# A change to a kernel

A Trainium2 kernel in Tile. Each change is traced through the code before it is run; then its result is given, and at the end why.

## The inputs

From the reference program:

~~~python
kernel_name = 'mk_gnn_ffn_d1_gnn_r8_61dbb5'
~~~

The reference program's inputs, by name, type and shape:

~~~text
x: float32 [1250, 512]
src: int32 [41250]
dst: int32 [41250]
L0_gnn_W1: float32 [128, 512]
L0_gnn_b1: float32 [128]
L0_gnn_W2: float32 [64, 128]
L0_gnn_b2: float32 [64]
L0_gnn_Wd1: float32 [128, 64]
L0_gnn_bd1: float32 [128]
L0_gnn_Wd2: float32 [256, 128]
L0_gnn_bd2: float32 [256]
L0_gnn_Wd3: float32 [512, 256]
L0_gnn_bd3: float32 [512]
L0_ffn_expert_weights: float32 [512, 2]
L0_ffn_expert_indices: int32 [512, 2]
L0_ffn_w1: float32 [8, 512, 256]
L0_ffn_w2: float32 [8, 256, 512]
~~~

## The kernel

This version passes the check below. Parts that the changes do not touch are left out, as marked.

~~~python
from contextlib import ExitStack
import concourse.bass as bass
import concourse.tile as tile
from concourse import mybir
from concourse.masks import make_identity
from concourse._compat import with_exitstack
F32 = mybir.dt.float32
F16 = mybir.dt.float16
BF16 = mybir.dt.bfloat16
U16 = mybir.dt.uint16
I32 = mybir.dt.int32
AF = mybir.ActivationFunctionType
OP = mybir.AluOpType
P = 128
LN_EPS = 1e-5
def kernel_body(tc, *args):
    nc = tc.nc
    with tc.tile_pool(name="flag", bufs=1) as pool:
        flag = pool.tile([1, 1], I32, name="flag")
        sorted_path(tc, flag, *args)
        missed = nc.values_load(flag[0:1, 0:1], min_val=0, max_val=1)
        with tc.If(missed == 1):
            general_path(tc, *args)
GN = 6
SL = 256
WIN = 896
GB = 8
# ... lines 28 to 35 stand in the diff
    tc: tile.TileContext,
    flag: bass.AP,
    x: bass.AP,
    src: bass.AP,
    dst: bass.AP,
    W1T: bass.AP,
# ... lines 42 to 50 left out
    ew: bass.AP,
    ei: bass.AP,
    w1: bass.AP,
    w2: bass.AP,
    out: bass.AP,
):
    nc = tc.nc
    N, D = x.shape
    E = src.shape[0]
    HID = W1T.shape[1]
    LAT = W2T.shape[1]
    D1 = Wd1T.shape[1]
    D2 = Wd2T.shape[1]
    NT = (N + P - 1) // P
    KD = D // P
    K2 = D2 // P
    TOK, TOPK = ew.shape
    TT = TOK // P
    NE, _, FF = w1.shape
    KF = FF // P
    assert HID == P and D1 == P and D == 512 and TOK == 512 and 2 * LAT == P
    NG = (N + GN - 1) // GN
    LASTG = (NG - 1) // SG * SG
    CG = (NG + 1) // 2
# ... lines 75 to 81 stand in the diff
    chunks = [(c, min(512, N - c)) for c in range(0, N, 512)]
# ... lines 83 to 92 stand in the diff
    wring = ctx.enter_context(tc.tile_pool(name="wring", bufs=WAHEAD))
    work = ctx.enter_context(tc.tile_pool(name="work", bufs=2))
    dram = ctx.enter_context(tc.tile_pool(name="dram", bufs=1, space=bass.MemoryType.DRAM))
    held = ctx.enter_context(tc.tile_pool(name="held", bufs=len(chunks), space=bass.MemoryType.PSUM))
    graph_only = ctx.enter_context(ExitStack())
    graph = graph_only.enter_context(tc.tile_pool(name="graph", bufs=1))
    ohp = graph_only.enter_context(tc.tile_pool(name="ohp", bufs=3))
    accs = graph_only.enter_context(tc.tile_pool(name="accs", bufs=2, space=bass.MemoryType.PSUM))
    mixed = graph_only.enter_context(tc.tile_pool(name="mixed", bufs=3, space=bass.MemoryType.PSUM))
    def held_bank(name):
        return held.tile([P, 512], F32, tag="held", name=name)
    def bank(name):
        return mixed.tile([P, 512], F32, tag="mixed", name=name)
    slope = (GN * E) // N
    half = WIN // 2
    last = E - WIN
    win = graph.tile([CG, 2, WIN], I32)
    rest = []
    for c in range(2):
# ... lines 112 to 114 left out
        cuts = sorted({0, lo, hi, inner[-1] + 1, CG})
        for a, b in zip(cuts[:-1], cuts[1:]):
            step = starts[a + 1] - starts[a] if b - a > 1 else 0
            assert all(starts[p] == starts[a] + step * (p - a) for p in range(a, b))
            piece = (
                win[a:b, c, :],
                bass.AP(tensor=dst.tensor, offset=dst.offset + starts[a], ap=[[step, b - a], [1, WIN]]),
# ... lines 122 to 124 left out
            else:
                rest.append(piece)
    for to, of in rest:
        nc.scalar.dma_start(out=to, in_=of)
    xs = big.tile([P, NT, D], F32)
    W1s = const.tile([P, KD, HID], F32)
    SOON = 5
    def load_x(t, q):
        q.dma_start(out=xs[: rows(t), t, :], in_=x[t * P : t * P + rows(t)])
    for t in range(SOON):
# ... lines 135 to 140 stand in the diff
    )
    iota_m = const.tile([P, P], F16)
    nc.gpsimd.iota(
        iota_m, pattern=[[1, P]], base=0, channel_multiplier=0, allow_small_or_imprecise_dtypes=True
    )
    iota_n = const.tile([P, GN, NT], F16)
    nc.gpsimd.iota(
        iota_n,
        pattern=[[TW, GN], [1, NT]],
# ... lines 150 to 157 left out
    nc.vector.tensor_scalar(node0, gi, float(GN), None, op0=OP.mult)
    first = const.tile([CG, 2], F32)
    nc.vector.tensor_scalar(first, gi, float(slope), float(half), op0=OP.mult, op1=OP.subtract)
    nc.vector.tensor_scalar(first, first, 0.0, float(last), op0=OP.max, op1=OP.min)
    lead = const.tile([CG, 2, 2], F32)
    nc.vector.tensor_scalar(lead[:, 0, :], gi, -float(GN), None, op0=OP.mult)
    nc.vector.tensor_scalar(lead[:, 1, :], gi, -float(GN * TW), None, op0=OP.mult)
# ... lines 165 to 168 left out
    eps = const.tile([P, 1], F32)
    nc.vector.memset(eps, LN_EPS)
    warm = const.tile([P, 1], F32)
    nc.scalar.activation(warm, eps, AF.Sqrt)
# ... lines 173 to 181 left out
    h2 = graph.tile([P, NT, LAT], F32)
    if NF < NT:
        edge = rows(NF) // 32 * 32
# ... lines 185 to 190 left out
    lates = [graph.tile([P, SG, NK], F16, name=f"on1_{i}") for i in range(3)]
    for late in lates:
        nc.vector.memset(late, 0.0)
    iota_d = graph.tile([P, 2, HT * CG, GN], F16)
    for c in range(2):
        nc.vector.tensor_copy(
            iota_d[:, c], iota_m[:, :GN].unsqueeze(1).broadcast_to([P, HT * CG, GN])
        )
    nc.vector.memset(iota_d[:, 0, CG:, :LATE], -1.0)
    nc.vector.memset(iota_d[:, 1, CG:LASTG, :LATE], -1.0)
    less = const.tile([CG, 2], F32)
    begin = const.tile([CG, 2], I32)
    sg = graph.tile([CG, 2, SL], I32)
    dg = graph.tile([CG, 2, SL], I32)
    winh = win.bitcast(U16).rearrange("p c (w two) -> p c w two", two=2)
    for c in range(2):
        junk = graph.tile([CG, WIN], F16, tag="junk", name=f"junk{c}")
        nc.vector.tensor_scalar(
# ... lines 209 to 213 left out
            op1=OP.add,
            accum_out=less[:, c : c + 1],
        )
        nc.vector.tensor_scalar(
            begin[:, c : c + 1],
            less[:, c : c + 1],
            first[:, c : c + 1],
            float(E - SL),
            op0=OP.add,
            op1=OP.min,
        )
        for a, to in ((dst, dg), (src, sg)):
            nc.gpsimd.indirect_dma_start(
                out=to[:, c, :],
                out_offset=None,
                in_=a.rearrange("(o e) -> o e", o=1),
                in_offset=bass.IndirectOffsetOnAxis(ap=begin[:, c : c + 1], axis=1),
            )
    PER = 512 // HID
    products = [held_bank(f"ph{j}") for j in range((NT + PER - 1) // PER)]
    def statistics(t):
        r = rows(t)
# ... lines 236 to 240 left out
    def center(t):
        r = rows(t)
        centered[t] = work.tile([P, D], F32, tag="xc", name=f"xc{t}")
# ... lines 244 to 246 left out
    def turned(t):
        r = rows(t)
# ... lines 249 to 251 left out
        pt = bank(f"pt{t}").rearrange("p (k r) -> p k r", k=KD)
        for k in range(KD):
            nc.tensor.transpose(pt[:, k, :r], xc[:r, k * P : (k + 1) * P], ident[:r, :r])
        xTs[t] = work.tile([P, KD, P], F32, tag="xT", name=f"xT{t}")
        nc.scalar.copy(xTs[t][:, :, :r], pt[:, :, :r])
    def product(t):
        r = rows(t)
        xT = xTs.pop(t)
        to = products[t // PER][:r, (t % PER) * HID : (t % PER + 1) * HID]
        for k in range(KD):
            nc.tensor.matmul(to, xT[:, k, :r], W1s[:, k, :], start=(k == 0), stop=(k == KD - 1))
# ... lines 263 to 265 left out
    def keys(c):
# ... lines 267 to 271 left out
        nc.scalar.activation(
            scaled, dg[:, c, :], AF.Identity, bias=lead[:, 1, c : c + 1], scale=float(TW)
# ... lines 274 to 290 left out
    def turn_keys(c, key_m, key_n, key_d):
        for key, to, name, copy in (
            (key_m, keys_m, "m", nc.scalar.copy),
            (key_n, keys_n, "n", nc.scalar.copy if c else nc.vector.tensor_copy),
            (key_d, keys_d, "d", nc.scalar.copy),
        ):
# ... lines 297 to 306 left out
            if name == "d":
                copy(to[:, c], view.unsqueeze(2).broadcast_to([P, HT * CG, 2]))
            else:
                view = view.rearrange("p (h g) -> p g h", h=HT)
                copy(to[:, c * CG : (c + 1) * CG], view.unsqueeze(3).broadcast_to([P, CG, HT, 4]))
    line = dram.tile([NT * P], F32, name="line")
    drow = big.tile([P, N], F32)
    rrow = win.rearrange("p c w -> p (c w)").bitcast(F32)[0:1, :N]
    ohd = graph.tile([P, HT, 2 * CG, GN], F16)
    def degree_rows(c):
        nc.vector.tensor_tensor(
# ... lines 318 to 321 left out
            .unsqueeze(3)
            .broadcast_to([P, HT, CG, GN // 2, 2]),
            op=OP.is_equal,
        )
    nodes = ohd.rearrange("p h g i -> p h (g i)")
    def degree_sums():
        pd = bank("pd")
        for t in range(NT):
            r = rows(t)
# ... lines 331 to 338 left out
        for r, ts in ((P, slice(0, NF)), (rows(NT - 1), slice(NF, NT))):
            nc.scalar.activation(root[:r, ts], pd[:r, ts], AF.Sqrt, bias=ones[:r])
        for r, ts in ((P, slice(0, NF)), (rows(NT - 1), slice(NF, NT))):
            nc.scalar.copy(deg[:r, ts], pd[:r, ts])
    def degree_row():
        for c, w in chunks:
            pr = bank(f"pr{c}")
# ... lines 346 to 350 left out
    def degree_inverse():
# ... lines 352 to 354 left out
        nc.sync.dma_start(
            out=drow, in_=bass.AP(tensor=line.tensor, offset=line.offset, ap=[[0, P], [1, N]])
# ... lines 357 to 359 left out
    def cut(h, parts, name):
        r, n = h.shape[0], h.free_size()
        low = work.tile([P, 512], F32, tag="low32", name=f"low{name}")[:r, :n]
        low = low.rearrange("p (a b) -> p a b", b=h.shape[2])
        nc.scalar.copy(parts[0], h)
        def middle():
            nc.vector.tensor_sub(low, h, parts[0])
            nc.scalar.copy(parts[1], low)
            cuts.append((slot[0], lambda: nc.vector.tensor_sub(parts[2], low, parts[1])))
        cuts.append((slot[0], middle))
    def cut_on():
        ready = [c for c in cuts if c[0] < slot[0]][:2]
        for c in ready:
# ... lines 373 to 379 left out
    def deviations(a, b):
        nc.scalar.activation(sd[:, a:b], mv[:, a:b, 1], AF.Sqrt, bias=eps)
    def scales(a, b):
        nc.vector.reciprocal(scale[:, a:b], sd[:, a:b])
        nc.vector.scalar_tensor_tensor(
            scale[:, a:b], scale[:, a:b], -1.0, dcol[:, a:b], op0=OP.mult, op1=OP.mult
        )
    def scaled_parts(j):
        ts = range(j * PER, min(NT, (j + 1) * PER))
        for t in ts:
            r = rows(t)
            nc.scalar.mul(
                hs[:r, t, :],
                products[j][:r, (t - ts[0]) * HID : (t - ts[0] + 1) * HID],
                scale[:r, t : t + 1],
            )
        s = slice(ts[0], ts[-1] + 1)
        cut(hs[:, s, :], [q[:, s, :] for q in hp], f"h{j}")
    T = big.tile([P, NT, NG * GN], BF16)
    supers = [(g, min(SG, NG - g)) for g in range(0, NG, SG)]
    def onehot(to, iota, key):
        n = iota.shape[1]
        j = key.shape[1]
        nc.vector.tensor_tensor(
            to.rearrange("p j (a f) -> p j a f", f=4),
            iota.rearrange("p (a f) -> p a f", f=4).unsqueeze(1).broadcast_to([P, j, n // 4, 4]),
            key.unsqueeze(2).broadcast_to([P, j, n // 4, 4]),
            op=OP.is_equal,
        )
    def source_rows(g0, ng):
        om = ohp.tile([P, SG * HT, P], F16, tag="om", name=f"om{g0}")
# ... lines 411 to 413 left out
    def target_rows(g0, ng):
        on0 = ohp.tile([P, SG, NK], F16, tag="on0", name=f"on0_{g0}")
        onehot(on0[:, :ng], iota_n, keys_n[:, g0 : g0 + ng, 0, :])
        on1 = lates[g0 // SG % len(lates)]
        n0 = LATE * NT if g0 < LASTG else 0
        onehot(on1[:, :ng, n0:], iota_n[:, n0:], keys_n[:, g0 : g0 + ng, 1, :])
        return on0, on1
    def count(g0, ng, oh, at):
        om, on0, on1 = oh
        acc = accs.tile([P, 512], F32, tag="acc", name=f"acc{g0}")
        for g in range(ng):
            n0 = g * NK
            nc.tensor.matmul(
                acc[:, n0 : n0 + NK], om[:, (at + g) * HT, :], on0[:, at + g, :], start=True, stop=False
            )
            nc.tensor.matmul(
                acc[:, n0 : n0 + NK],
                om[:, (at + g) * HT + 1, :],
                on1[:, at + g, :],
# ... lines 433 to 435 left out
        nc.scalar.copy(
            T[:, :, g0 * GN : (g0 + ng) * GN],
            acc[:, : ng * NK].rearrange("p (d t) -> p t d", t=NT),
        )
    pieces = []
    def fill(n):
        for _ in range(min(n, len(pieces))):
            pieces.pop(0)()
# ... lines 444 to 450 stand in the diff
        loops = []
        if hi > lo:
            loop = identb[:r, lo - t * P : hi - t * P]
            loops = [(s, m, loop, lo - c, hi - c) for s, m in stationaries]
# ... lines 455 to 461 stand in the diff
                stop=stop and i == len(order) - 1,
            )
    def first_layer(c, w):
        box = {}
        def part(t):
            if t == 0:
                box["ps"] = bank(f"l1_{c}")
                nc.tensor.matmul(
                    box["ps"][:, :w], b1r, rrow[:, c : c + w], start=True, stop=False
                )
            spread(box["ps"], c, w, t, [(q, HID) for q in hp], False, t == NT - 1)
        def finish():
            nc.scalar.activation(h1T[:, c : c + w], box["ps"][:, :w], AF.Relu)
        def second():
            p2 = bank(f"p2_{c}")
            ts = range(c // P, (c + w + P - 1) // P)
            for t in ts:
                r = rows(t)
                j = (t - ts[0]) * LAT
                nc.tensor.matmul(
                    p2[:r, j : j + LAT], h1T[:, t * P : t * P + r], W2s, start=True, stop=True
                )
            for t in ts:
                r = rows(t)
                j = (t - ts[0]) * LAT
                nc.scalar.mul(h2[:r, t, :], p2[:r, j : j + LAT], dcol2[:r, t : t + 1])
            s = slice(ts[0], ts[-1] + 1)
            cut(h2[:, s, :], [h2hm[:, s, :LAT], h2hm[:, s, LAT:], h2lo[:, s, :]], f"g{c}")
        pieces.extend([lambda t=t: part(t) for t in range(NT)])
        pieces.append(finish)
        pieces.append(second)
    sums = {}
    def second_parts(c, w, ts, thick):
        def part(t):
# ... lines 496 to 517 stand in the diff
    center(1)
    first_keys = keys(0)
    turned(0)
    turned(1)
    product(0)
    product(1)
# ... lines 524 to 533 left out
    W2s = const.tile([P, LAT], F32)
    nc.sync.dma_start(out=W2s, in_=W2T)
    Wd1s = const.tile([P, D1], F32)
    for k in range(2):
        nc.sync.dma_start(out=Wd1s[k * LAT : (k + 1) * LAT, :], in_=Wd1T)
# ... lines 539 to 543 left out
    nc.sync.dma_start(out=b1r, in_=b1.rearrange("(o f) -> o f", o=1))
    b2s = column(b2, LAT, "b2s")
    bd1s = column(bd1, D1, "bd1s")
    bd2s = [column(bd2[k * P : (k + 1) * P], P, f"bd2s{k}") for k in range(K2)]
    nc.sync.dma_start(out=Wd2s, in_=Wd2T)
    nc.sync.dma_start(out=Wd3s, in_=Wd3T.rearrange("(k p) f -> p k f", p=P))
# ... lines 550 to 557 stand in the diff
    bias1 = const.tile([P, 1], F32)
    def latent_bias():
        pb = bank("pb")
        nc.tensor.matmul(pb[:, 0:1], Wd1s[:LAT], b2s, start=True, stop=True)
        nc.scalar.activation(bias1, pb[:, 0:1], AF.Identity, bias=bd1s)
    BL = TT * TOPK
    oh = const.tile([P, BL, NE], F16)
    upto = const.tile([P, BL + 1, NE], F16)
    tri = const.tile([P, P], F16)
    every = const.tile([P, P], F16)
    ids = const.tile([P, BL], F32)
    info = const.tile([P, BL, 5], BF16)
    ranks = const.tile([P, BL, NE], F32)
# ... lines 571 to 581 stand in the diff
        pool.affine_select(
            out=tri,
            in_=tri,
            pattern=[[1, P]],
            compare_op=OP.is_gt,
            fill=0.0,
            base=0,
            channel_multiplier=-1,
        )
        pool.memset(every, 1.0)
        pool.memset(upto[:, 0, :], 0.0)
        pool.iota(
            row, pattern=[[0, 1]], base=0, channel_multiplier=1, allow_small_or_imprecise_dtypes=True
        )
        e = const.tile([P, TT, TOPK], F32, name="e")
        diff = const.tile([P, TT], F32, name="diff")
        share = const.tile([P, TT, TOPK], F32, name="share")
        a = const.tile([P, TT], F32, name="wa")
        b = const.tile([P, TT], F32, name="wb")
        pool.tensor_copy(e, eis)
        pool.tensor_sub(diff, e[:, :, 0], e[:, :, 1])
        pair = ids.rearrange("p (t k) -> p t k", k=TOPK)
# ... lines 604 to 611 stand in the diff
        for k in range(TOPK):
# ... lines 613 to 621 stand in the diff
            )
        run = oh
        for i, step in enumerate((1, 2, 4)):
            to = upto[:, 1:] if step == 4 else const.tile([P, BL, NE], F16, name=f"run{i}")
            pool.tensor_copy(to[:, :step], run[:, :step])
            pool.tensor_add(to[:, step:], run[:, step:], run[:, : BL - step])
            run = to
        base = const.tile([P, BL], F32, name="base")
        pool.iota(
            base,
            pattern=[[P, TT], [0, TOPK]],
            base=-TOK,
# ... lines 634 to 637 left out
        pool.tensor_copy(info[:, :, 1], row.broadcast_to([P, BL]))
        left = share.rearrange("p t k -> p (t k)")
# ... lines 640 to 643 left out
    def router_ranks():
        pr = bank("pr")[:, : BL * NE]
        nc.tensor.matmul(
            pr, every, upto[:, :BL].rearrange("p b e -> p (b e)"), start=True, stop=False
        )
        nc.tensor.matmul(pr, tri, oh.rearrange("p b e -> p (b e)"), start=False, stop=True)
        nc.scalar.copy(ranks, pr.rearrange("p (b e) -> p b e", e=NE))
    def router_places():
        pool.tensor_mul(ranks, ranks, oh)
        n = NE
        while n > 1:
            n //= 2
            pool.tensor_add(ranks[:, :, :n], ranks[:, :, :n], ranks[:, :, n : 2 * n])
        rank = ranks[:, :, 0]
        def new(name):
# ... lines 659 to 675 stand in the diff
        chunks_of = chunk.rearrange("p (t k) -> p t k", k=TOPK)
        pool.tensor_sub(refused[:, BL:], chunks_of[:, :, 0], chunks_of[:, :, 1])
        pool.tensor_single_scalar(refused[:, BL:], refused[:, BL:], 0.0, op=OP.is_equal)
        none = new("none")
        pool.tensor_single_scalar(none, refused[:, :BL], float(ST), op=OP.mult)
        pool.tensor_add(chunk, chunk, none)
        pool.tensor_single_scalar(none[:, :TT], refused[:, BL:], float(2 * ST), op=OP.mult)
        pool.tensor_add(chunks_of[:, :, 1], chunks_of[:, :, 1], none[:, :TT])
        in_chunk = const.tile([P, BL, ST], BF16, name="in_chunk")
        for b in range(BL):
            pool.tensor_scalar(
                at_row[:, b, :], iota_m, at[:, b : b + 1], None, op0=OP.is_equal
            )
            pool.tensor_scalar(
                in_chunk[:, b, :], iota_m[:, :ST], chunk[:, b : b + 1], None, op0=OP.is_equal
            )
        pool.tensor_tensor(
            parts,
            in_chunk.unsqueeze(2).broadcast_to([P, BL, 5, ST]),
            info.unsqueeze(3).broadcast_to([P, BL, 5, ST]),
# ... lines 696 to 723 stand in the diff
    plan = {
        (0, 0): both(product, 3) + [lambda: turn_keys(1, *late_keys)],
        (0, 2): both(statistics, 5),
        (0, 1): both(turned, 4, 5),
        (0, 3): both(statistics, 6) + both(degree_rows, 0, 1),
        (1, 0): both(product, 4) + [degree_sums] + both(turned, 6),
        (1, 2): [degree_inverse] + both(statistics, 7),
        (1, 1): [lambda: deviations(0, SPLIT)] + both(product, 5) + both(turned, 7),
        (1, 3): both(statistics, 8) + [lambda: scales(0, SPLIT), weights],
        (2, 0): both(product, 6) + both(turned, 8) + both(scaled_parts, 0),
        (2, 2): both(statistics, 9),
        (2, 1): [lambda: deviations(SPLIT, NT)] + both(product, 7) + both(turned, 9),
        (2, 3): [lambda: scales(SPLIT, NT)],
        (3, 0): both(product, 8) + both(scaled_parts, 1),
# ... lines 738 to 744 stand in the diff
    for k, (g0, ng) in enumerate(supers):
        om, on0, on1 = made.pop(k)
        for at in range(0, SG, GB):
            if k + 1 < len(supers):
                if at == 0:
                    ahead = (source_rows(*supers[k + 1]),)
                else:
                    made[k + 1] = (*ahead, *target_rows(*supers[k + 1]))
            if at < ng:
                count(g0 + at, min(GB, ng - at), (om, on0, on1), at)
# ... lines 755 to 766 stand in the diff
    def add_last_bias(t):
        r = rows(t)
        nc.vector.tensor_add(xs[:r, t, :], xs[:r, t, :], bd3s[:r])
    for t in range(TT):
        add_last_bias(t)
    begun = done // P
    half = TT + 2
    fill(len(pieces))
    first_layer(done, N - done)
    last = pieces.pop()
    def thick(c, ts):
        return second_parts(*c, ts, thick=True)
    def thin(c, ts):
        return second_parts(*c, ts, thick=False)
    pieces.extend(thick(c0, range(half)) + thin(c0, range(half)))
    pieces.append(last)
    pieces.extend(thick(c0, range(half, begun)) + thin(c0, range(half, begun)))
    pieces.extend(thick(c1, range(begun)))
    while pieces:
        fill(1)
        cut_on()
    while cuts:
        cut_on()
    pieces.extend(thin(c0, range(begun, NT)) + thick(c0, range(begun, NT)))
# ... lines 791 to 798 stand in the diff
    )
    def bank(name):
        return psum.tile([P, 512], F32, tag="ps", name=name)
    z, y1, y2 = {}, {}, {}
    def latent(c, w):
        z[c] = work.tile([P, 512], F32, tag="z", name=f"z{c}")
        nc.vector.tensor_mul(z[c][:, :w], sums[c][:, :w], drow[:, c : c + w])
    def decode1(c, w):
        p1 = bank(f"pd1_{c}")
# ... lines 808 to 810 left out
    def decode2(c, w):
        y2[c] = post.tile([P, K2, 512], F32, tag=f"y2_{c}", name=f"y2_{c}")
        for k in range(K2):
            p2 = bank(f"pd2_{c}_{k}")
# ... lines 815 to 818 left out
    def decode3(c, t):
        r = rows(t)
        p3 = bank(f"pd3_{t}")
# ... lines 822 to 831 left out
    x2 = post.tile([P, TT, D], F32)
    mv2 = post.tile([P, TT, 2], F32)
    sd2 = post.tile([P, TT], F32)
    rs2 = post.tile([P, TT], F32)
    x2d = dram.tile([TOK + 1, D], F32, name="x2d")
    zeros = post.tile([1, D], F32)
    pool.memset(zeros, 0.0)
    nc.sync.dma_start(out=x2d[TOK : TOK + 1, :], in_=zeros)
    xg = {}
    def second_stats(t):
# ... lines 842 to 844 left out
        nc.scalar.activation(sd2[:, t : t + 1], mv2[:, t, 1:2], AF.Sqrt, bias=eps)
    def second_norm(t):
        nc.vector.reciprocal(rs2[:, t : t + 1], sd2[:, t : t + 1])
        nc.vector.tensor_scalar(
# ... lines 849 to 853 left out
            op1=OP.mult,
        )
        nc.sync.dma_start(out=x2d[t * P : (t + 1) * P, :], in_=x2[:, t, :])
    def fetch(j):
        xg[j] = rings.tile([P, D], F32, tag="xg", name=f"xg{j}")
        pool.indirect_dma_start(
            out=xg[j],
            out_offset=None,
            in_=x2d[:],
            in_offset=bass.IndirectOffsetOnAxis(ap=tokens[:, j : j + 1], axis=0),
        )
    xgT = post.tile([P, KD, NE, CAP], F32)
    turns = [0]
    def second_turn(j):
        pt = bank(f"qt{j}").rearrange("p (k r) -> p k r", k=KD)
        for k in range(KD):
            nc.tensor.transpose(pt[:, k, :], xg[j][:, k * P : (k + 1) * P], ident)
# ... lines 871 to 927 stand in the diff
    latent(*c0)
    fill(4)
    pieces.extend(thin(c1, range(begun, NT)) + thick(c1, range(begun, NT)))
    pieces.extend(thick(c2, range(NT - 1)) + thin(c2, range(NT)) + thick(c2, range(NT - 1, NT)))
    fill(begun - 4 + 2 * (NT - begun))
    latent(*c1)
    decode1(*c0)
    for t in range(TT, NT):
        add_last_bias(t)
    fill(NT - 1)
    decode2(*c0)
    fill(len(pieces))
    latent(*c2)
    gelu = const.tile([P, 1], F32, name="gelu")
    for t in range(TT):
        decode3(0, t)
        second_stats(t)
        if t:
# ... lines 946 to 964 stand in the diff
            if fetched:
                fetch(fetched.pop(0))
    turn_next(0)
    covered = const.tile([P, 1], F32, name="covered")
    over = const.tile([P, 1], F32, name="over")
    nc.vector.tensor_reduce(covered, deg, mybir.AxisListType.X, OP.add)
    nc.vector.tensor_reduce(over, refused, mybir.AxisListType.X, OP.add)
    nc.vector.tensor_sub(covered, covered, over)
    turn_next(1)
    hidden(0)
# ... lines 975 to 992 stand in the diff
    tc: tile.TileContext,
    x: bass.AP,
    src: bass.AP,
    dst: bass.AP,
    W1T: bass.AP,
    b1: bass.AP,
# ... lines 999 to 1006 left out
    ew: bass.AP,
    ei: bass.AP,
    w1: bass.AP,
    w2: bass.AP,
    out: bass.AP,
):
    nc = tc.nc
    N, D = x.shape
    E = src.shape[0]
    HID = W1T.shape[1]
    LAT = W2T.shape[1]
    D1 = Wd1T.shape[1]
    D2 = Wd2T.shape[1]
    NT = (N + P - 1) // P
    NPAD = NT * P
    KD = D // P
    K2 = D2 // P
    TOK, TOPK = ew.shape
    TT = TOK // P
    NE, _, FF = w1.shape
    KF = FF // P
    assert HID == P and D1 == P and D == 512 and TOK == 512
    def rows(t):
        return min(P, N - t * P)
    chunks = [(c, min(512, N - c)) for c in range(0, N, 512)]
    NB = 3
    WB = (N + NB - 1) // NB
    blocks = [(b * WB, min(WB, N - b * WB)) for b in range(NB)]
    WAHEAD = 3
    const = ctx.enter_context(tc.tile_pool(name="gconst", bufs=1))
    big = ctx.enter_context(tc.tile_pool(name="gbig", bufs=1))
    wring = ctx.enter_context(tc.tile_pool(name="gwring", bufs=WAHEAD))
    ohp = ctx.enter_context(tc.tile_pool(name="gohp", bufs=2))
    work = ctx.enter_context(tc.tile_pool(name="gwork", bufs=2))
    psum = ctx.enter_context(tc.tile_pool(name="gpsum", bufs=8, space=bass.MemoryType.PSUM))
    def bank(name):
        return psum.tile([P, 512], F32, tag="ps", name=name)
# ... lines 1044 to 1047 left out
    edges_i = const.tile([P, 2, EC], I32)
    nc.vector.memset(edges_i, -1)
    for k, (a, q) in enumerate(((src, nc.sync), (dst, nc.scalar))):
# ... lines 1051 to 1069 left out
    eps = const.tile([P, 1], F32)
    nc.vector.memset(eps, LN_EPS)
    edges = const.tile([P, 2, EC], F32)
    nc.vector.tensor_copy(edges, edges_i)
    xs = big.tile([P, NT, D], F32)
    NF = N // P
    nc.sync.dma_start(out=xs[:, :NF, :], in_=x[: NF * P].rearrange("(t p) d -> p t d", p=P))
    if NF < NT:
        nc.sync.dma_start(out=xs[: rows(NF), NF, :], in_=x[NF * P :])
    W1s = const.tile([P, KD, HID], F32)
    nc.scalar.dma_start(out=W1s, in_=W1T.rearrange("(k p) f -> p k f", p=P))
    W2s = const.tile([P, LAT], F32)
    nc.scalar.dma_start(out=W2s, in_=W2T)
    Wd1s = const.tile([LAT, D1], F32)
# ... lines 1084 to 1086 left out
    Wd3s = const.tile([P, K2, D], F32)
# ... lines 1088 to 1093 left out
    b2s = column(b2, LAT, "b2s")
    bd1s = column(bd1, D1, "bd1s")
    bd2s = [column(bd2[k * P : (k + 1) * P], P, f"bd2s{k}") for k in range(K2)]
    bd3s = const.tile([P, D], F32)
    nc.scalar.dma_start(
        out=bd3s, in_=bass.AP(tensor=bd3.tensor, offset=bd3.offset, ap=[[0, P], [1, D]])
    )
    ews = const.tile([P, TT, TOPK], F32)
    nc.scalar.dma_start(out=ews, in_=ew.rearrange("(t p) k -> p t k", p=P))
    eis = const.tile([P, TT, TOPK], I32)
    nc.scalar.dma_start(out=eis, in_=ei.rearrange("(t p) k -> p t k", p=P))
    expert_w = {}
    def load_expert(e):
        if e < NE:
            a = wring.tile([P, KD, FF], F32, tag="w1", name=f"w1_{e}")
            nc.sync.dma_start(out=a, in_=w1[e].rearrange("(k p) f -> p k f", p=P))
            b = wring.tile([P, KF, D], F32, tag="w2", name=f"w2_{e}")
            nc.sync.dma_start(out=b, in_=w2[e].rearrange("(k p) f -> p k f", p=P))
            expert_w[e] = (a, b)
    for e in range(WAHEAD):
        load_expert(e)
    def normalised(t, r, name):
# ... lines 1116 to 1120 left out
        nc.scalar.activation(sd[:r], mv[:r, 1:2], AF.Sqrt, bias=eps[:r])
        rs = work.tile([P, 1], F32, tag="rs", name=f"{name}rs{t}")
        nc.vector.reciprocal(rs[:r], sd[:r])
        xn = work.tile([P, D], F32, tag="xn", name=f"{name}xn{t}")
        nc.vector.tensor_scalar(
            xn[:r], xs[:r, t, :], mv[:r, 0:1], rs[:r], op0=OP.subtract, op1=OP.mult
        )
        return xn
    def transposed(xn, r, to, name):
        pt = bank(name).rearrange("p (k r) -> p k r", k=KD)
        for k in range(KD):
            nc.tensor.transpose(pt[:, k, :r], xn[:r, k * P : (k + 1) * P], ident[:r, :r])
        nc.scalar.copy(to, pt[:, :, :r])
# ... lines 1134 to 1189 left out
    def spread(h, m, c, w, name):
        ps = bank(name)
        for t in range(NT):
            r = rows(t)
            nc.tensor.matmul(
                ps[:m, :w], h[:r, t, :m], T[:r, t, c : c + w], start=(t == 0), stop=(t == NT - 1)
            )
        u = work.tile([P, 512], F32, tag="u", name=f"u{name}")
        nc.vector.tensor_mul(u[:m, :w], ps[:m, :w], drow[:m, c : c + w])
        return u
# ... lines 1200 to 1264 left out
    def expert(e):
        hT = work.tile([P, KF, TOK], F32, tag="hT", name=f"hT{e}")
# ... lines 1267 to 1278 left out
    def combine(e, hT):
        for t in range(TT):
            py = bank(f"ey{e}_{t}")
# ... lines 1282 to 1298 left out
    hT = expert(0)
    for e in range(NE):
# ... lines 1301 to 1303 left out
        hT = ahead
# ... lines 1305 to 1311 left out
def kernel(**inputs):
# ... lines 1313 to 1319 left out
    for name in _INS:
# ... lines 1321 to 1323 left out
        args.append(
            nc.dram_tensor(f"in_{name}_dram", a.shape, _mybir.dt.from_np(a.dtype), kind="ExternalInput").ap()
        )
    shape = _np.shape(inputs["x"])
    args.append(nc.dram_tensor("out_dram", shape, _mybir.dt.float32, kind="ExternalOutput").ap())
# ... lines 1329 to 1332 left out
~~~

## The check

Each version is built for the chip and then run in the instruction-level simulator with its race detector on. The run must end, and the outputs must be finite and agree with the reference within bounds. A version can fail by a data race, a semaphore race, a deadlock, NaN or inf, wrong values, a read of memory that it has not written, or a refusal by the build. The simulator fills memory that was never written with NaN and refuses most reads of bytes that still belong to an earlier tile. Tile gives a tile its slot at its first write; tiles of one tag take their slots in the order in which the code first writes them, while other ready work may be reordered; a deadlock over slots is found when the kernel is built.

## Change 1, to the kernel above

~~~diff
--- before.py
+++ after.py
@@ -28,8 +28,9 @@
 SG = 16
 LATE = 2
 TW = 16
-DBL = 384
 CAP = 160
+SHARED = ((0, 1, 2, 3), (4, 5, 6), (7,))
+LAYER = (4, 8, 10, 12)
 @with_exitstack
 def sorted_path(
     ctx: ExitStack,
@@ -75,7 +76,7 @@
     NK = GN * NT
     HT = SL // P
     assert HT == 2 and CG <= P and NT <= TW and GB * NK <= 512
-    assert LATE * NT % 4 == 0 and NK % 4 == 0 and DBL % P == 0 and DBL % (SG * GN) == 0
+    assert LATE * NT % 4 == 0 and NK % 4 == 0
     def rows(t):
         return min(P, N - t * P)
     NF = N // P
@@ -83,10 +84,10 @@
     WAHEAD = 3
     MORE = 2
     REST = CAP - P
-    BAT = P // REST
-    ST = NE + NE // BAT
-    SLOTS = ST * P
-    assert TOPK == 2 and P % REST == 0 and NE % BAT == 0 and KF * CAP <= 512
+    ST = NE + len(SHARED)
+    share_of = {e: b for b, es in enumerate(SHARED) for e in es}
+    assert TOPK == 2 and REST == 32 and KF * CAP <= 512
+    assert sorted(share_of) == list(range(NE)) and all(len(es) * REST <= P for es in SHARED)
     ctx.enter_context(tc.manual_schedule())
     const = ctx.enter_context(tc.tile_pool(name="const", bufs=1))
     big = ctx.enter_context(tc.tile_pool(name="big", bufs=1))
@@ -135,6 +136,10 @@
         load_x(t, nc.sync)
         if t == 0:
             nc.sync.dma_start(out=W1s, in_=W1T.rearrange("(k p) f -> p k f", p=P))
+    ews = const.tile([P, TT, TOPK], F32)
+    eis = const.tile([P, TT, TOPK], I32)
+    nc.sync.dma_start(out=eis, in_=ei.rearrange("(t p) k -> p t k", p=P))
+    nc.sync.dma_start(out=ews, in_=ew.rearrange("(t p) k -> p t k", p=P))
     gi = const.tile([CG, 2], F32)
     nc.gpsimd.iota(
         gi, pattern=[[CG, 2]], base=0, channel_multiplier=1, allow_small_or_imprecise_dtypes=True
@@ -444,7 +449,7 @@
     h1T = graph.tile([P, N], F32)
     h2hm = big.tile([P, NT, 2 * LAT], BF16)
     h2lo = big.tile([P, NT, LAT], BF16)
-    def spread(ps, c, w, t, stationaries, start, stop):
+    def spread(ps, c, w, t, stationaries, start, stop, row0=0):
         r = rows(t)
         lo, hi = max(c, t * P), min(c + w, t * P + r)
         whole = [(s, m, T[:r, t, c : c + w], 0, w) for s, m in stationaries]
@@ -455,7 +460,7 @@
         order = whole + loops if start else loops + whole[::-1]
         for i, (s, m, moving, a, b) in enumerate(order):
             nc.tensor.matmul(
-                ps[:m, a:b],
+                ps[row0 : row0 + m, a:b],
                 s[:r, t, :m],
                 moving,
                 start=start and i == 0,
@@ -496,22 +501,26 @@
             if t == 0 and thick:
                 sums[c] = held_bank(f"l2_{c}")
             pair = (h2hm, 2 * LAT) if thick else (h2lo, LAT)
-            spread(sums[c], c, w, t, [pair], t == 0 and thick, t == NT - 1 and thick)
+            row0 = 0 if thick else t % 2 * LAT
+            spread(sums[c], c, w, t, [pair], t == 0 and thick, t == NT - 1 and thick, row0)
         return [lambda t=t: part(t) for t in ts]
     Wd2s = const.tile([P, D2], F32)
     Wd3s = const.tile([P, K2, D], F32)
     bd3s = const.tile([P, D], F32)
-    ews = const.tile([P, TT, TOPK], F32)
-    eis = const.tile([P, TT, TOPK], I32)
-    expert_w = {}
+    first_w, second_w = {}, {}
+    def ring_of(e):
+        return wring if e % (WAHEAD + MORE) < WAHEAD else wpost
+    def load_first(e):
+        if e < NE:
+            first_w[e] = ring_of(e).tile([P, KD, FF], F32, tag="w1", name=f"w1_{e}")
+            nc.sync.dma_start(out=first_w[e], in_=w1[e].rearrange("(k p) f -> p k f", p=P))
+    def load_second(e):
+        if e < NE:
+            second_w[e] = ring_of(e).tile([P, KF, D], F32, tag="w2", name=f"w2_{e}")
+            nc.sync.dma_start(out=second_w[e], in_=w2[e].rearrange("(k p) f -> p k f", p=P))
     def load_expert(e):
-        if e < NE:
-            ring = wring if e % (WAHEAD + MORE) < WAHEAD else wpost
-            a = ring.tile([P, KD, FF], F32, tag="w1", name=f"w1_{e}")
-            nc.sync.dma_start(out=a, in_=w1[e].rearrange("(k p) f -> p k f", p=P))
-            b = ring.tile([P, KF, D], F32, tag="w2", name=f"w2_{e}")
-            nc.sync.dma_start(out=b, in_=w2[e].rearrange("(k p) f -> p k f", p=P))
-            expert_w[e] = (a, b)
+        load_first(e)
+        load_second(e)
     statistics(0)
     center(0)
     statistics(1)
@@ -550,8 +559,6 @@
     nc.sync.dma_start(
         out=bd3s, in_=bass.AP(tensor=bd3.tensor, offset=bd3.offset, ap=[[0, P], [1, D]])
     )
-    nc.sync.dma_start(out=ews, in_=ew.rearrange("(t p) k -> p t k", p=P))
-    nc.sync.dma_start(out=eis, in_=ei.rearrange("(t p) k -> p t k", p=P))
     def weights():
         for e in range(WAHEAD):
             load_expert(e)
@@ -571,11 +578,11 @@
     refused = const.tile([P, BL + TT], F32)
     at_row = graph.tile([P, BL, P], BF16)
     parts = const.tile([P, BL, 5, ST], BF16)
-    lists = const.tile([P, 5, ST], F32)
+    lists = const.tile([P, 5, TOPK, ST], F32)
     row = const.tile([P, 1], F32)
     tokens = const.tile([P, ST], I32)
-    targets = const.tile([P, ST], I32)
-    wslot = const.tile([P, ST], F32)
+    targets = const.tile([P, TOPK, ST], I32)
+    wslot = const.tile([P, TOPK, ST], F32)
     pool = nc.gpsimd
     def router_pairs():
         pool.memset(tri, 1.0)
@@ -604,8 +611,6 @@
         pool.tensor_single_scalar(a, diff, 0.0, op=OP.max)
         pool.tensor_sub(pair[:, :, 0], e[:, :, 0], a)
         pool.tensor_add(pair[:, :, 1], e[:, :, 1], a)
-        pool.tensor_scalar(a, diff, 0.0, -float(2 * NE), op0=OP.is_equal, op1=OP.mult)
-        pool.tensor_add(pair[:, :, 0], pair[:, :, 0], a)
         def chosen(to, w, op):
             pool.tensor_single_scalar(to, diff, 0.0, op=op)
             pool.tensor_mul(to, to, w)
@@ -613,9 +618,18 @@
             chosen(a, ews[:, :, k], OP.is_lt)
             chosen(b, ews[:, :, 1 - k], OP.is_gt)
             pool.tensor_add(share[:, :, k], a, b)
-        pool.tensor_add(b, ews[:, :, 0], ews[:, :, 1])
-        chosen(a, b, OP.is_equal)
-        pool.tensor_add(share[:, :, 1], share[:, :, 1], a)
+        total = const.tile([P, TT], F32, name="total")
+        twice = const.tile([P, TOPK, TT], F32, name="twice")
+        pool.tensor_add(total, ews[:, :, 0], ews[:, :, 1])
+        pool.tensor_single_scalar(a, diff, 0.0, op=OP.is_equal)
+        pool.tensor_single_scalar(b, e[:, :, 0], float(NE - 1), op=OP.is_equal)
+        pool.tensor_mul(twice[:, 1, :], a, b)
+        pool.tensor_sub(twice[:, 0, :], a, twice[:, 1, :])
+        for k in range(TOPK):
+            pool.tensor_mul(a, twice[:, k, :], total)
+            pool.tensor_add(share[:, :, k], share[:, :, k], a)
+            pool.tensor_single_scalar(a, twice[:, 1 - k, :], -float(2 * NE), op=OP.mult)
+            pool.tensor_add(pair[:, :, k], pair[:, :, k], a)
         for b in range(BL):
             pool.tensor_scalar(
                 oh[:, b, :], iota_m[:, :NE], ids[:, b : b + 1], None, op0=OP.is_equal
@@ -659,17 +673,19 @@
             return const.tile([P, BL], F32, name=name)
         beyond, batch, chunk, at = new("beyond"), new("batch"), new("chunk"), new("at")
         pool.tensor_single_scalar(beyond, rank, float(P), op=OP.is_ge)
-        pool.tensor_single_scalar(batch, ids, float(BAT), op=OP.is_ge)
-        for b in range(2, NE // BAT):
-            pool.tensor_single_scalar(chunk, ids, float(b * BAT), op=OP.is_ge)
-            pool.tensor_add(batch, batch, chunk)
-        pool.tensor_single_scalar(chunk, batch, float(NE), op=OP.add)
-        pool.tensor_sub(chunk, chunk, ids)
+        pool.tensor_single_scalar(chunk, ids, -1.0, op=OP.mult)
+        pool.tensor_scalar(at, ids, float(REST), -float(P), op0=OP.mult, op1=OP.add)
+        for b in range(1, len(SHARED)):
+            e0 = SHARED[b][0]
+            pool.tensor_single_scalar(batch, ids, float(e0), op=OP.is_ge)
+            pool.tensor_add(chunk, chunk, batch)
+            pool.tensor_single_scalar(
+                batch, batch, float(REST * (SHARED[b - 1][0] - e0)), op=OP.mult
+            )
+            pool.tensor_add(at, at, batch)
+        pool.tensor_single_scalar(chunk, chunk, float(NE), op=OP.add)
         pool.tensor_mul(chunk, chunk, beyond)
         pool.tensor_add(chunk, chunk, ids)
-        pool.tensor_single_scalar(at, batch, -float(BAT), op=OP.mult)
-        pool.tensor_add(at, at, ids)
-        pool.tensor_scalar(at, at, float(REST), -float(P), op0=OP.mult, op1=OP.add)
         pool.tensor_mul(at, at, beyond)
         pool.tensor_add(at, at, rank)
         pool.tensor_single_scalar(refused[:, :BL], rank, float(CAP), op=OP.is_ge)
@@ -696,28 +712,33 @@
             op=OP.mult,
         )
     def router_lists():
-        pl = bank("pl")[:, : 5 * ST]
+        pl = bank("pl")
+        n = 5 * ST
         for b in range(BL):
             nc.tensor.matmul(
-                pl,
+                pl[:, b % TOPK * n : b % TOPK * n + n],
                 at_row[:, b, :],
                 parts[:, b].rearrange("p c j -> p (c j)"),
-                start=(b == 0),
-                stop=(b == BL - 1),
-            )
-        nc.scalar.copy(lists, pl.rearrange("p (c j) -> p c j", j=ST))
+                start=(b < TOPK),
+                stop=(b >= BL - TOPK),
+            )
+        nc.scalar.copy(
+            lists, pl[:, : TOPK * n].rearrange("p (k c j) -> p c k j", k=TOPK, j=ST)
+        )
     def router_tokens():
-        token, other = lists[:, 0, :], lists[:, 1, :]
+        token, other = lists[:, 0], lists[:, 1]
         pool.tensor_add(token, token, other)
-        pool.tensor_scalar(token, token, float(TOK), 0.0, op0=OP.add, op1=OP.max)
-        pool.tensor_single_scalar(token, token, float(TOK), op=OP.min)
-        pool.tensor_copy(tokens, token)
+        pool.tensor_single_scalar(token, token, float(TOK), op=OP.add)
+        pool.tensor_add(other[:, 0], token[:, 0], token[:, 1])
+        pool.tensor_scalar(other[:, 0], other[:, 0], -float(TOK), 0.0, op0=OP.add, op1=OP.max)
+        pool.tensor_single_scalar(other[:, 0], other[:, 0], float(TOK), op=OP.min)
+        pool.tensor_copy(tokens, other[:, 0])
         pool.tensor_single_scalar(other, token, float(TOK), op=OP.is_equal)
-        pool.tensor_mul(other, other, row.broadcast_to([P, ST]))
+        pool.tensor_mul(other, other, row.unsqueeze(2).broadcast_to([P, TOPK, ST]))
         pool.tensor_add(other, other, token)
         pool.tensor_copy(targets, other)
-        pool.tensor_add(wslot, lists[:, 4, :], lists[:, 3, :])
-        pool.tensor_add(wslot, wslot, lists[:, 2, :])
+        pool.tensor_add(wslot, lists[:, 4], lists[:, 3])
+        pool.tensor_add(wslot, wslot, lists[:, 2])
     def both(f, *ts):
         return [lambda t=t: f(t) for t in ts]
     SPLIT = PER * (NT // PER)
@@ -738,7 +759,7 @@
         (3, 1): both(product, 9) + both(scaled_parts, 2) + [degree_row],
     }
     router_pairs()
-    plan[(4, 1)] = [router_ranks, router_places]
+    plan[(2, 0)] = plan[(2, 0)] + [router_ranks, router_places]
     plan[(5, 1)] = [latent_bias]
     plan[(11, 1)] = [router_lists, router_tokens]
     done = 0
@@ -755,12 +776,12 @@
             for step in plan.get((k, at // GB), ()):
                 step()
             cut_on()
-            if k > 3:
-                fill(3 if k < 8 else 4)
+            if k >= LAYER[0]:
+                fill(3 if k < LAYER[1] else 4)
             for step in plan.get((k, 2 + at // GB), ()):
                 step()
         ready = min(N, (g0 + ng) * GN)
-        if ready - done >= DBL and ready < N:
+        if k + 1 in LAYER:
             first_layer(done, ready - done)
             done = ready
     c0, c1, c2 = chunks
@@ -791,8 +812,10 @@
     fill(len(pieces))
     graph_only.close()
     XG = 5
+    YB = 7
     post = ctx.enter_context(tc.tile_pool(name="post", bufs=1, reuse_waits="tile"))
     rings = ctx.enter_context(tc.tile_pool(name="rings", bufs=XG, reuse_waits="tile"))
+    ybufs = ctx.enter_context(tc.tile_pool(name="ybufs", bufs=YB, reuse_waits="tile"))
     wpost = ctx.enter_context(tc.tile_pool(name="wpost", bufs=MORE, reuse_waits="tile"))
     psum = ctx.enter_context(
         tc.tile_pool(name="psum", bufs=5, space=bass.MemoryType.PSUM, reuse_waits="tile")
@@ -871,57 +894,71 @@
         if j < NE:
             to = xgT[:, :, j, :P]
         else:
-            b = j - NE
-            to = xgT[:, :, b * BAT : (b + 1) * BAT, P:]
-            pt = pt.rearrange("p k (e r) -> p k e r", e=BAT)
+            es = SHARED[j - NE]
+            to = xgT[:, :, es[0] : es[0] + len(es), P:]
+            pt = pt[:, :, : len(es) * REST].rearrange("p k (e r) -> p k e r", r=REST)
         (nc.scalar.copy if turns[0] % 2 else nc.vector.tensor_copy)(to, pt)
         turns[0] += 1
     hT = {}
     def hidden(e):
-        hT[e] = post.tile([P, KF, CAP], F32, tag=f"hT{e % (BAT + 1)}", name=f"hT{e}")
+        hT[e] = post.tile([P, KF, CAP], F32, tag=f"hT{e % 5}", name=f"hT{e}")
         ph = held_bank(f"eh{e}")[:, : KF * CAP].rearrange("p (f s) -> p f s", f=KF)
         for f in range(KF):
             for k in range(KD):
                 nc.tensor.matmul(
                     ph[:, f, :],
-                    expert_w[e][0][:, k, f * P : (f + 1) * P],
+                    first_w[e][:, k, f * P : (f + 1) * P],
                     xgT[:, k, e, :],
                     start=(k == 0),
                     stop=(k == KD - 1),
                 )
         nc.scalar.activation(hT[e], ph, AF.Gelu)
-    def deliver(j, py):
-        y = rings.tile([P, D], F32, tag="y", name=f"y{j}")
-        cut_at = D // 2
-        nc.scalar.mul(y[:, cut_at:], py[:, cut_at:], wslot[:, j : j + 1])
-        nc.vector.tensor_scalar(y[:, :cut_at], py[:, :cut_at], wslot[:, j : j + 1], None, op0=OP.mult)
-        pool.indirect_dma_start(
+    def results(j):
+        es = (j,) if j < NE else SHARED[j - NE]
+        py = bank(f"ey{j}")
+        for f in range(KF):
+            for i, e in enumerate(es):
+                a, b, to = (0, P, py) if j < NE else (P, CAP, py[i * REST : (i + 1) * REST])
+                nc.tensor.matmul(
+                    to, hT[e][:, f, a:b], second_w[e][:, f, :], start=(f == 0), stop=(f == KF - 1)
+                )
+        n = P if j < NE else len(es) * REST
+        kinds = [k for k in range(TOPK) if es != ((NE - 1,), (0,))[k]]
+        y = {}
+        for k in kinds:
+            y[k] = ybufs.tile([P, D], F32, tag="y", name=f"y{j}_{k}")
+            if k:
+                nc.vector.tensor_scalar(
+                    y[k][:n], py[:n], wslot[:n, k, j : j + 1], None, op0=OP.mult
+                )
+            else:
+                nc.scalar.mul(y[k][:n], py[:n], wslot[:n, k, j : j + 1])
+        ready[j] = (es, n, y)
+    ready = {}
+    delivered = []
+    def deliver(k, j):
+        es, n, y = ready[j]
+        ins = pool.indirect_dma_start(
             out=out[:, :],
-            out_offset=bass.IndirectOffsetOnAxis(ap=targets[:, j : j + 1], axis=0),
-            in_=y,
+            out_offset=bass.IndirectOffsetOnAxis(ap=targets[:n, k, j : j + 1], axis=0),
+            in_=y[k][:n],
             in_offset=None,
             compute_op=OP.add,
-        )
-    def results(e):
-        py = bank(f"ey{e}")
-        for f in range(KF):
-            nc.tensor.matmul(
-                py, hT[e][:, f, :P], expert_w[e][1][:, f, :], start=(f == 0), stop=(f == KF - 1)
-            )
-        deliver(e, py)
-    def further_results(b):
-        py = bank(f"er{b}")
-        for f in range(KF):
-            for i in range(BAT):
-                e = b * BAT + i
-                nc.tensor.matmul(
-                    py[i * REST : (i + 1) * REST],
-                    hT[e][:, f, P:],
-                    expert_w[e][1][:, f, :],
-                    start=(f == 0),
-                    stop=(f == KF - 1),
-                )
-        deliver(NE + b, py)
+        ).ins
+        for k0, j0, es0, ins0 in delivered:
+            low, high = (es, es0) if k < k0 else (es0, es)
+            if k != k0 and j != j0 and low[0] < high[-1]:
+                order(ins, ins0)
+            else:
+                tc.declare_no_dep(ins, ins0, reason="rows of different tokens")
+        delivered.append((k, j, es, ins))
+    def order(ins, ins0):
+        tc.add_manual_dep(
+            ins,
+            ins0.name,
+            mybir.DependencyInfo(mybir.DependencyClass.Sync, mybir.DependencyReason.DATA),
+            reason="rows of a token in both",
+        )
     for e in range(WAHEAD, WAHEAD + MORE):
         load_expert(e)
     pieces.extend(thin(c1, range(begun)))
@@ -946,19 +983,19 @@
             second_norm(t - 1)
         if t == TT - 2:
             decode1(*c1)
-    nc.scalar.activation(gelu, eps, AF.Gelu)
     second_norm(TT - 1)
-    queue = [j for b in range(NE // BAT) for j in (b * BAT, NE + b, *range(b * BAT + 1, (b + 1) * BAT))]
+    queue = [j for b, es in enumerate(SHARED) for j in (es[0], NE + b, *es[1:])]
     fetched, made_up = list(queue), list(queue)
     for _ in range(XG):
         fetch(fetched.pop(0))
     decode1(*c2)
     decode2(*c1)
     decode2(*c2)
+    nc.scalar.activation(gelu, eps, AF.Gelu)
     for t in range(TT, NT):
         decode3(c1[0] if t < 2 * TT else c2[0], t)
     def turn_next(e):
-        need = {e, NE + e // BAT}
+        need = {e, NE + share_of[e]}
         while need & set(made_up):
             j = made_up.pop(0)
             second_turn(j)
@@ -975,18 +1012,28 @@
     pc = bank("pc")
     nc.tensor.matmul(pc[0:1, 0:1], covered, ones, start=True, stop=True)
     nc.vector.tensor_scalar(flag, pc[0:1, 0:1], float(E), None, op0=OP.not_equal)
-    for e in range(NE):
-        if e + 2 < NE:
-            turn_next(e + 2)
+    def first(e):
         if e + 1 < NE:
-            hidden(e + 1)
-        last_of_batch = e % BAT == BAT - 1
-        if last_of_batch and e == NE - 1:
-            further_results(e // BAT)
-        results(e)
-        if last_of_batch and e < NE - 1:
-            further_results(e // BAT)
-        load_expert(e + WAHEAD + MORE)
+            turn_next(e + 1)
+        if e:
+            hidden(e)
+            load_first(e + WAHEAD + MORE)
+    load_first(WAHEAD + MORE)
+    steps = (
+        "f1 s0 L0 f2 s1 L1 H1 f3 s2 L2 s3 s8 L8 H8 L3 H3 H2 f4 f5 s4 L4 H4 f6 s5 L5 s9 L9 s6 L6 H9 H5 f7"
+        " H6 s10 H10 s7 H7"
+    )
+    for step in steps.split():
+        what, j = step[0], int(step[1:])
+        if what == "f":
+            first(j)
+        elif what == "s":
+            results(j)
+            if j == NE:
+                for e in range(WAHEAD + MORE, NE):
+                    load_second(e)
+        else:
+            deliver("LH".index(what), j)
 @with_exitstack
 def general_path(
     ctx: ExitStack,
~~~

### Trace

1. The hunks in order.
 - Constants: `DBL` goes; `SHARED` and `LAYER = (4, 8, 10, 12)` come.
 - Slot counts: `ST = 8 + 3 = 11`.
 - `ews`, `eis` are loaded earlier.
 - `spread` gains `row0`; thin parts go to PSUM rows 0 or 64.
 - Expert weights are split into `first_w` and `second_w`, same rings and tags.
 - `lists`, `targets`, `wslot` gain a `TOPK` axis.
 - `router_pairs` treats doubled tokens by `twice`; `router_places` uses `SHARED`.
 - `router_lists` accumulates two column groups in one bank; `router_tokens` follows the new axis.
 - `router_ranks` and `router_places` move to `(2, 0)`.
 - `first_layer` is called when `k + 1 in LAYER`.
 - `ybufs` has 7 buffers; `hidden`, `results` and `deliver` are rewritten, with `declare_no_dep` and manual edges; the tail runs a list of steps.

2. `row0`. `h2hm` puts two 64-row halves into rows 0..127 of `sums[c]`, and `Wd1s` holds `Wd1T` in both halves. A low part added to rows 64..127 for odd `t` is thus summed with the same weights. Thick `t = 0` has `start=True` over all 128 rows and comes before every thin piece of its chunk: c0 and c1 list thick first, and c2 starts with `thick(c2, range(NT - 1))`. Rows 64..127 are a legal column tile for 64 columns. This closes.

3. `LAYER`. The plan reaches `product, 9`, and `GB * NK <= 512` gives NT ≤ 10, so NT = 10 and N > 1152. A super covers `SG * GN = 96` nodes. The calls are:
 - k = 3: ready 384, `first_layer(0, 384)`.
 - k = 7: ready 768, `first_layer(384, 384)`.
 - k = 9: ready 960, `first_layer(768, 192)`.
 - k = 11: ready 1152, `first_layer(960, 192)`.
 - after the loop: `first_layer(1152, N - 1152)`.
 The removed assertion demanded `DBL % P == 0`. Now 960 = 7.5 × 128. Does any line rely on whole tiles?

4. `second` for c = 768, w = 192: `ts = range(c // P, (c + w + P - 1) // P)` is range(6, 1087 // 128) = range(6, 8). For t = 7, `r = 128`, and the matmul reads `h1T[:, t * P : t * P + r]`, columns 896..1023. `finish` wrote `h1T[:, c : c + w]`, columns 768..959. Who writes 960..1023? Only `finish` of the call with c = 960.

5. Could that later `finish` come first? `pieces` is popped from the front. A call adds 10 parts, `finish` and `second`, 12 in all. The k = 3 call's 12 are gone by k = 5. The k = 7 call's 12 are used up within k = 8 and 9, where `fill(4)` runs twice per super. The k = 9 call's 12 run as 8 in k = 10 and 4 at k = 11, at = 0, so `second` for 768 is issued there. `first_layer(960, 192)` is called only at the end of k = 11. The read stands earlier in the code than the only write of those bytes, and a dependency tracker can then only make the later write wait for the read. `h1T` is one `graph` tile, `[P, N]`, and no printed line fills it beforehand. Columns 960..1023 of all 128 partitions are unwritten at the read.

6. Is it harmless afterwards? The matmul uses these columns as stationary ones, so p2 rows 64..127 of tile 7 become NaN, then `nc.scalar.mul(h2[:r, t, :], ...)` and `cut` carry them on. The call with c = 960 has `ts = range(7, 9)` and rewrites tile 7 with right values. The outputs could therefore recover, but the read of never-written memory has happened on every schedule.

7. `router_lists`. BL = 8, n = 55. b = 0 writes columns 0..54 with `start=True`; b = 1 writes 55..109 with `start=True`; b = 2 goes to 0..54 with `start=False`. The Trainium skill's PSUM page states that a first-of-group matmul clears the written-bits over the whole 2 KiB bank in the quadrants it touches. b = 1 thus clears the bits of 0..54, and b = 2 overwrites b = 0's sum. The first token tile's k = 0 pairs are lost: `token` stays at TOK there, `wslot` is 0, and up to 128 tokens lose one expert's share. `covered` uses only `deg` and `refused`, so the flag does not catch this. It is a second certain fault, issued at k = 11, at = 8.

8. In `results`, interleaved groups for SHARED use 32-row quadrants at 0, 32, 64, 96. Their bits are separate, so that interleaving is sound. For j = 9, n = 96 and only 96 rows are read; for j = 10, 32. The unwritten rows of `py` are not read.

9. Buffers in the tail. `y` order is 0_0, 1_0, 1_1, 2_0, 2_1, 3_0, 3_1, then 8_0 and 8_1 reuse the slots of 0_0 and 1_0, after L0 and L1. y4, y5, y9, y6, y10_1 and y7_1 take slots freed by further deliveries. All stand earlier. `hT5` reuses `hT0` after s0 and s8. `load_second(5..7)` follows s8, the last user of w2_0..w2_2. No slot cycle is found. `xgT` for expert e has its own and its shared rows by `turn_next` before `hidden(e)`.

10. `deliver`. Undeclared orders leave the pairs of one kind, or of one slot list, free. Real tokens differ there; a token whose two pairs fall in one chunk is refused. Empty slots aim at `TOK + row` in several of these DMAs, accumulating zero with no order. Whether the race detector resolves those rows despite `declare_no_dep` is not printed. If it does, it would report later than step 5, since the deliveries are in the tail.

11. Other moved work: `router_ranks` at `(2, 0)` reads `upto`, `oh`, `tri`, written by `router_pairs()` called before the loop, and `eis`, `ews` are loaded ahead of it. This closes.

12. Ranking. Steps 4 and 5 give a certain read of `h1T` columns 960..1023 before any write, met at k = 11, at = 0. Step 7's lost partial sums come slightly later. Step 10 is only possible. The forecast is failure by a read of never-written memory; NaN on the way is its nearest alternative label.

Verdict before the run: it reads memory that it has not written, or goes out of bounds (chance of passing: 3 in 100).

### Result

The version read memory that it had not written, or went out of bounds.

~~~text
RuntimeError: Attempt to read data for sbuf tensor h1T_201 (id: 53) accessed memory that's partially uninitialized
~~~

## Trying a fix

Steps 3 to 5 found this fault: `h1T_201` in the message is the `h1T` tile, and `second` for c = 768, w = 192 reads its columns 960..1023 before the call with c = 960 fills them. The same patch mends step 7's start flags in `router_lists`.

~~~diff
--- before.py
+++ after.py
@@ -480,5 +480,5 @@
         def second():
             p2 = bank(f"p2_{c}")
-            ts = range(c // P, (c + w + P - 1) // P)
+            ts = range(c // P, NT if c + w == N else (c + w) // P)
             for t in ts:
                 r = rows(t)
@@ -715,5 +715,5 @@
         pl = bank("pl")
         n = 5 * ST
-        for b in range(BL):
+        for b in sorted(range(BL), key=lambda b: b % TOPK):
             nc.tensor.matmul(
                 pl[:, b % TOPK * n : b % TOPK * n + n],
~~~

The call with c = 768 now takes tile 6 only, and the call with c = 960 takes tiles 7 and 8, so every column read is written and no tile is missed. The two sums in `pl` run one after the other, so no start clears an open sum. What remains is the tail, which the first failure hid: the unordered accumulating deliveries, whose empty slots share rows from TOK on, may be reported as a race. Chance of passing: 74 in 100.

The patched version failed with a data race.

~~~text
RaceCondition: Single-core race (core 0)
READ(out_dram) without proper synchronization with prior op WRITE(out_dram) that updates DMASW7_49 to 32, but this READ only waited on DMASW7_49 >= 16. Both are SDMA packets (numbered per (queue, engine) ring, over the whole run, in the order their producers registered them): prior is packet #15 on SWDGE queue 0 (qPoolDynamic) engine 10; current is packet #16 on SWDGE queue 0 (qPoolDynamic) engine 10: same ring (engine 10), but no packet from #15 up to (not including) #16 carries DMB, and a bit on the later packet itself orders nothing before it. Remedy: DMB on the earlier packet (or one betwe [cut]
[cut]
~~~

### A second try, on top of the first

The first try's fault is gone; another that it hid now shows. An accumulating delivery reads `out_dram` beside an earlier one's write. Counting `qPoolDynamic` transfers from 0 gives 4 edge gathers, 9 fetches, L0 at 13, one fetch, L1 at 15, H1 at 16, which fits #15 and #16 if each has one packet per engine. The rest of the message is cut. L1 and H1 have j == j0, so `deliver` declares them independent. Their tokens differ, but an empty slot p aims at TOK + p in both. The declaration is thus untrue for any two deliveries, of one kind as well. 18 or more lists of up to 128 rows do not fit past TOK, so one spare block goes to each kind, and deliveries of one kind are ordered. L against H stays free where their tokens differ.

~~~diff
--- before.py
+++ after.py
@@ -735,5 +735,7 @@
         pool.tensor_copy(tokens, other[:, 0])
         pool.tensor_single_scalar(other, token, float(TOK), op=OP.is_equal)
+        pool.tensor_single_scalar(wslot[:, 1], other[:, 1], float(P), op=OP.mult)
         pool.tensor_mul(other, other, row.unsqueeze(2).broadcast_to([P, TOPK, ST]))
+        pool.tensor_add(other[:, 1], other[:, 1], wslot[:, 1])
         pool.tensor_add(other, other, token)
         pool.tensor_copy(targets, other)
@@ -948,5 +950,5 @@
         for k0, j0, es0, ins0 in delivered:
             low, high = (es, es0) if k < k0 else (es0, es)
-            if k != k0 and j != j0 and low[0] < high[-1]:
+            if k == k0 or (j != j0 and low[0] < high[-1]):
                 order(ins, ins0)
             else:
~~~

Empty slots of kind 0 now add zero to rows 512..639 and those of kind 1 to rows 640..767, all below N > 1152, so a free pair shares no row. Every other pair waits. `wslot` is only scratch there and is rewritten two statements later. Remaining risks are a semaphore shared by two unordered deliveries, or a detector that compares whole tensors; in-order waits on the Pool queue make the first unlikely. Chance of passing: 76 in 100.

The patched version passed the check.

The patched version passed, though it was not run on a chip. It cures the race and gives up overlap within each kind. "untrue for any two deliveries" goes too far: two deliveries share a spare row only where both have an empty slot at the same p. The rewrite of `wslot` is the third statement after its last use as scratch, not the second; the order is still sound. L against H of one list stays declared free and passes with its blocks separated. No run tested the `router_lists` hunk alone.

## Why change 1 failed

For `h1T`, the deciding rule is the check's refusal of unwritten bytes. Before the change, `DBL % P == 0` and `DBL % (SG * GN) == 0` together kept every inner call on whole tiles, so rounding up mattered only at N.

For the deliveries, the Trainium skill's DMA page states that an accumulate reads its destination and writes it later, with nothing holding the bytes in between. Within one ring, a later packet's read is not ordered after an earlier packet's write. The kernel before the change had no `declare_no_dep` that took these accesses out of Tile's tracking.

On a chip (not run) the `h1T` read alone would likely do no harm: by the printed code the call at 960 recomputes tile 7 of `h2` and its parts before `second_parts` uses them. The delivery race, on the spare rows, would likely do none either: both writers add zero there, and no real token aims at those rows. The lost sums in `router_lists` are a separate fault, and that one would harm a chip.

The trace in hindsight. The forecast was right. Steps 3 to 5 decided it, and their numbers recount correctly.

Step 7's fault is real by the PSUM page, but no run reported it. The patched version lacks it, because it finishes all of k = 0 before k = 1 starts.

Step 10 left open whether the detector looks past `declare_no_dep`. The first try's run showed that it does, in the tail as that step expected. In the patched version L and H of one list are still declared independent and pass, which bears out the shared spare rows as the cause for that pair.

To carry over. When a change moves the boundaries at which a producer is called, check each boundary against the consumer's tile size: rounding up at an inner boundary reads columns that only the next call writes. When a change declares two accesses independent, check their padding rows as well as their real ones.
